# A change to a kernel

A Trainium2 kernel in raw Bass. Each change is traced through the code before it is run; then its result is given, and at the end why.

## The inputs

From the reference program:

~~~python
kernel_name = 'mk_gnn_resnorm_d2_gnn_r8_9c9253'
~~~

The reference program's inputs, by name, type and shape:

~~~text
x: float32 [2500, 256]
src: int32 [82500]
dst: int32 [82500]
edge_attr_3: float32 [82500, 3]
edge_attr_64: float32 [82500, 64]
edge_attr_8: float32 [82500, 8]
edge_weight: float32 [82500]
L0_gnn_fc_w1: float32 [8, 64]
L0_gnn_fc_w2: float32 [64, 320]
L0_gnn_lin_w0: float32 [64, 64]
L0_gnn_lin_w1: float32 [64, 64]
L1_gnn_Wq: float32 [256, 256]
L1_gnn_bq: float32 [256]
L1_gnn_Wk: float32 [256, 256]
L1_gnn_bk: float32 [256]
L1_gnn_Wv: float32 [256, 256]
L1_gnn_bv: float32 [256]
L1_gnn_We: float32 [64, 32]
L1_gnn_be: float32 [32]
L1_gnn_Wo: float32 [256, 256]
L1_gnn_bo: float32 [256]
L1_gnn_ln1_g: float32 [256]
L1_gnn_ln1_b: float32 [256]
L1_gnn_ln2_g: float32 [256]
L1_gnn_ln2_b: float32 [256]
L1_gnn_W1: float32 [256, 1024]
L1_gnn_b1: float32 [1024]
L1_gnn_W2: float32 [1024, 256]
L1_gnn_b2: float32 [256]
L1_gnn_alpha: float32 [1]
L1_gnn_beta: float32 [1]
~~~

## The kernel

This version passes the check below. Parts that the changes do not touch are left out, as marked.

~~~python
from contextlib import ExitStack
import numpy as np
import concourse.bass as bass
from concourse import mybir
F32 = mybir.dt.float32
BF16 = mybir.dt.bfloat16
I32 = mybir.dt.int32
ALU = mybir.AluOpType
ACT = mybir.ActivationFunctionType
AX = mybir.AxisListType
P = 128
NODES = 2500
EDGES = 82500
MUL = 64
D = 4 * MUL
# ... lines 16 to 22 left out
FT = FF // 128
EPS = 1e-5
AVG_NEIGH = 16.0
WINDOWS = -(-NODES // P)
# ... lines 27 to 41 left out
FAR = 4096.0
NEG = -1.0e30
FIRST = -3.0e38
# ... lines 45 to 50 stand in the diff
GROUPS = EDGES_PAD // GROUP
ROW = DH + 2
HEAD = DH + 1
# ... lines 54 to 60 stand in the diff
class Held:
    pass
def step_of(nc, eng, code_row, i):
    code = eng.value_load(code_row[0:1, bass.ds(i, 1)], min_val=0, max_val=(SUPERS - 1) * SPAN + IDLE)
    sc = nc.s_assert_within(eng.snap(code // SPAN), 0, SUPERS - 1,
                            skip_runtime_bounds_check_because="a step's code holds a super-chunk's number")
    w = nc.s_assert_within(eng.snap(code % SPAN), 0, IDLE,
                           skip_runtime_bounds_check_because="a step's code holds a window's number")
    return sc, w
def one_hots(dve, g, out, sc, w):
    nodes = g.iota_node[:, bass.ds(w * (P // 2), P)].rearrange("p (a n) -> p a n", a=1).broadcast_to([P, CHUNKS, P])
    receivers = g.rec[:, bass.ds(sc * CHUNKS, CHUNKS), 0:1].broadcast_to([P, CHUNKS, P])
    return dve.tensor_tensor(out, nodes, receivers, ALU.is_equal)
def stage_tables(nc, g):
    with ExitStack() as ctx:
        def sb(name, shape, dt=F32):
            return ctx.enter_context(nc.sbuf_tensor(name, shape, dt))
# ... lines 78 to 92 left out
        has = sb("has", [P, 2])
# ... lines 94 to 96 left out
        after = sb("after", [P, 2])
# ... lines 98 to 102 left out
        total = sb("total", [1, 2])
# ... lines 104 to 131 left out
        t_lin = g.lasting.enter_context(nc.semaphore("t_lin"))
# ... lines 133 to 180 left out
        def _(act):
# ... lines 182 to 184 left out
            act.activation(length[:], length[:], ACT.Sqrt).then_inc(t_act, 1)
# ... lines 186 to 219 left out
        def _(dve):
            done = [0]
            def then(ins):
                done[0] += 1
                ins.then_inc(t_dve, 1)
                dve.wait_ge(t_dve, done[0])
# ... lines 226 to 284 left out
            with dve.Fori(0, blocks) as b:
                steps = iota_step[:, bass.ds(b * 512, 512)]
                for c in range(2):
                    dve.tensor_scalar(from_first[:, c, :], steps, first[:, c:c + 1], None, ALU.is_ge).then_inc(t_from, 1)
                    dve.wait_ge(t_from, b * 2 + c + 1)
                    ins = dve.scalar_tensor_tensor(member[:, c, :], steps, after[:, c:c + 1], from_first[:, c, :],
# ... lines 291 to 295 left out
                dve.reciprocal(inv_len[:], longer[:]).then_inc(t_code, 1)
# ... lines 297 to 303 left out
                dve.tensor_copy(g.code[:, bass.ds(b * 512, 512)], code_t[:]).then_inc(t_code, 1)
# ... lines 305 to 308 left out
def stage_messages(nc, g):
    with ExitStack() as ctx:
        def sb(name, shape, dt=F32):
            return ctx.enter_context(nc.sbuf_tensor(name, shape, dt))
# ... lines 313 to 325 left out
        m_snd = [g.lasting.enter_context(nc.semaphore(f"m_snd{u}")) for u in range(TURN)]
# ... lines 327 to 340 left out
        def _(sp):
# ... lines 342 to 344 left out
            def load(i, u):
# ... lines 346 to 348 left out
                sp.dma_start(emb[at:at + 2 * NB, u // 2 % 2, :],
                             g.emb_t[:, bass.ds(sc * (SUPER // 2), SUPER // 2)]).then_inc(m_emb[u % 2], 16)
# ... lines 351 to 356 left out
        def _(pool):
            turns = pool.value_load(g.turns[0:1, 0:1], min_val=0, max_val=MAX_TURNS)
            def senders(i, u):
                sc, _w = step_of(nc, pool, g.code, i)
                pool.wait_ge(m_prod, i + 1)
                pool.tensor_copy(idx[:, u, :], g.src_i[:, bass.ds(sc * CHUNKS, CHUNKS)]).then_inc(m_idx, 1)
            def gather(i, u):
                pool.wait_ge(m_idx, i + 1)
                pool.sem_inc(g.asked, 1)
                for c in range(CHUNKS):
                    pool.indirect_dma_start(
                        out=feat[:, u, c, 0, :, :].rearrange("p a b -> p (a b)"), out_offset=None, in_=g.x_rows,
                        in_offset=bass.IndirectOffsetOnAxis(ap=idx[:, u, c:c + 1], axis=0),
# ... lines 370 to 379 left out
        def _(act):
            turns = act.value_load(g.turns[0:1, 0:1], min_val=0, max_val=MAX_TURNS)
            def prepare(i, u, landed):
                sc, _w = step_of(nc, act, g.code, i)
                act.activation(rec_a[:, u % 2, :, :], g.rec[:, bass.ds(sc * CHUNKS, CHUNKS), :],
                               ACT.Copy).then_inc(m_reca, 1)
# ... lines 386 to 494 left out
def stage_order(nc, g):
    with ExitStack() as ctx:
        def sb(name, shape, dt=F32):
            return ctx.enter_context(nc.sbuf_tensor(name, shape, dt))
# ... lines 499 to 508 left out
        within = sb("within", [P, WINDOWS])
# ... lines 510 to 592 left out
            def then(ins):
                done[0] += 1
                ins.then_inc(r_dve, 1)
                dve.wait_ge(r_dve, done[0])
# ... lines 597 to 644 left out
def stage_project(nc, g):
    SETS = GROUPS // 2 + 1
    APART = GROUPS - SETS
    with ExitStack() as ctx:
        def sb(name, shape, dt=F32):
            return ctx.enter_context(nc.sbuf_tensor(name, shape, dt))
        w_qkv = sb("w_qkv", [P, 2, 3 * D])
        bias = sb("bias", [P, 3 * D])
# ... lines 653 to 662 left out
        mv = sb("mv", [P, 2, 2])
        dev = sb("dev", [P, 2])
        rstd = sb("rstd", [P, 2])
        eps = sb("eps", [P, 1])
# ... lines 667 to 672 left out
        to = sb("to2", [P, 2], I32)
# ... lines 674 to 687 left out
        p_x1put = g.lasting.enter_context(nc.semaphore("p_x1put"))
        p_qput = g.lasting.enter_context(nc.semaphore("p_qput"))
# ... lines 690 to 712 left out
        p_place = g.lasting.enter_context(nc.semaphore("p_place"))
        p_info = g.lasting.enter_context(nc.semaphore("p_info"))
        block = ctx.enter_context(nc.Block())
        @block.sync
        def _(sp):
# ... lines 718 to 726 left out
            def window(w, u, last):
                sp.wait_ge(p_xn, w + 1)
                sp.dma_start(xw[:, u, :], g.x_rows[bass.ds(w * P + 2 * P, P), :]).then_inc(p_x[u], 16)
# ... lines 730 to 771 left out
        def _(pool):
            for w in range(WINDOWS):
                pool.indirect_dma_start(
                    out=g.info, out_offset=bass.IndirectOffsetOnAxis(ap=g.rank_i[:, w:w + 1], axis=0),
                    in_=g.info_s[:, w, :], in_offset=None).then_inc(p_place, 16)
            pool.wait_ge(p_place, 16 * WINDOWS)
            pool.dma_start(g.info_p[:], g.info.rearrange("(w p) c -> p w c", p=P)).then_inc(p_info, 16)
            def put_x1(w, u):
                pool.tensor_copy(to[:, u:u + 1], g.rank_i[:, bass.ds(w, 1)]).then_inc(p_to, 1)
# ... lines 781 to 783 left out
                pool.indirect_dma_start(
                    out=g.x1_rows, out_offset=bass.IndirectOffsetOnAxis(ap=to[:, u:u + 1], axis=0),
                    in_=x1[:, u, :], in_offset=None).then_inc(p_x1put, 16)
            def put_q(w, u):
                pool.wait_ge(p_q, w + 2)
                pool.sem_inc(g.asked, 1)
                pool.indirect_dma_start(
                    out=g.q_rows, out_offset=bass.IndirectOffsetOnAxis(ap=to[:, u:u + 1], axis=0),
                    in_=q[:, u, :], in_offset=None).then_inc(p_qput, 16)
# ... lines 793 to 811 left out
        def _(act):
# ... lines 813 to 815 left out
            def set_out(w):
# ... lines 817 to 821 left out
                act.activation(beside[half:, :], g.sums[half:, bass.ds(w * 2, 1), 0:D].rearrange("p a d -> p (a d)"),
                               ACT.Copy).then_inc(p_agg, 1)
            def sums_out(w):
                act.wait_ge(p_turn, w + 2)
                act.activation(agg_t[:].rearrange("p a b -> p (a b)"), ps_a[:, 0:D], ACT.Copy).then_inc(p_aggt, 1)
            def deviations(w):
                for n in range(2):
                    act.wait_ge(p_stat, w * 2 + n + 1)
                    act.activation(dev[:, n:n + 1], mv[:, n, 1:2], ACT.Sqrt, bias=eps[:]).then_inc(p_dev, 1)
            def edge_data(s, u):
                pair = bass.ds(s, APART + 1)
                act.activation(rows[:, u, :, :, DH], ew_g[:, pair, :][:, ::APART, :], ACT.Copy)
                act.activation(rows[:, u, :, :, DH + 1].bitcast(I32), src_g[:, pair, :][:, ::APART, :],
                               ACT.Copy).then_inc(p_rows, 1)
# ... lines 836 to 841 left out
            with act.Fori(0, WINDOWS // 2) as t:
                for u in range(2):
# ... lines 844 to 846 left out
                    for k in range(2):
                        ins = act.activation(xn_t[:, k, :], ps_n[:, k * P:(k + 1) * P], ACT.Identity,
                                             bias=shift[:, k:k + 1], scale=gain[:, k:k + 1])
# ... lines 850 to 904 left out
        def _(dve):
# ... lines 906 to 911 left out
            dve.memset(eps[:], EPS).then_inc(p_zero, 1)
# ... lines 913 to 915 left out
            def norms(w, u, landed):
                link = [w * NORMS]
                def then(ins):
                    link[0] = link[0] + 1
                    ins.then_inc(p_norm, 1)
                    dve.wait_ge(p_norm, link[0])
# ... lines 922 to 925 left out
                for n, (of, to) in enumerate(((y[:], x1[:, u, :]), (x1[:, u, :], xn[:]))):
                    then(dve.bn_stats(stats[:, n, :], of))
                    dve.memset(spare[:], 0.0)
                    dve.bn_aggr(mv[:, n, :], stats[:, n, :]).then_inc(p_stat, 1)
# ... lines 930 to 945 left out
            dve.tensor_scalar(bias[:, 0:D], bias[:, 0:D], float(DH) ** -0.5, None, ALU.mult).then_inc(p_bias, 1)
# ... lines 947 to 965 left out
def stage_attend(nc, g):
    with ExitStack() as ctx:
        def sb(name, shape, dt=F32):
            return ctx.enter_context(nc.sbuf_tensor(name, shape, dt))
# ... lines 970 to 972 left out
        after = sb("after2", [WINDOWS, 1])
        late = sb("late", [WINDOWS, 1])
        less = sb("less", [WINDOWS, 1])
        zero = sb("zero_d", [P, 1])
        total = sb("total2", [1, 1])
        total_i = sb("total_i2", [1, 1], I32)
        third = sb("third", [1, 1])
        third_i = sb("third_i", [1, 1], I32)
        whole_f = sb("whole_f", [1, 1])
# ... lines 982 to 984 left out
        node = sb("node_c", [P, 1])
# ... lines 986 to 1012 left out
        score = sb("score", [P, RING, SLOTS + 1, HEADS])
        beyond = sb("beyond", [P, RING, SLOTS])
# ... lines 1015 to 1021 left out
        att_t = sb("att_t", [P, 2, P])
        x1 = sb("x1", [P, D])
        xn = sb("xn5", [P, D])
        xn_t = sb("xn_t5", [P, 2, P])
# ... lines 1026 to 1033 stand in the diff
        rstd = sb("rstd5", [P, 2])
        eps = sb("eps5", [P, 1])
        spare = sb("spare5", [P, 1])
        ps_a = ctx.enter_context(nc.psum_tensor("ps_att", [P, 512], F32))
        ps_f = ctx.enter_context(nc.psum_tensor("ps_ff", [P, 512], F32))
        w_pe = ctx.enter_context(nc.semaphore("w_pe"))
        w_act = ctx.enter_context(nc.semaphore("w_act"))
# ... lines 1041 to 1047 stand in the diff
        v_edge = [g.lasting.enter_context(nc.semaphore(f"v_edge{u}")) for u in range(RING)]
        v_kv = [g.lasting.enter_context(nc.semaphore(f"v_kv{u}")) for u in range(RING)]
        v_used = ctx.enter_context(nc.semaphore("v_used"))
        v_read = ctx.enter_context(nc.semaphore("v_read"))
        v_own = ctx.enter_context(nc.semaphore("v_own"))
        v_old = ctx.enter_context(nc.semaphore("v_old"))
# ... lines 1054 to 1058 left out
        v_sum = ctx.enter_context(nc.semaphore("v_sum"))
# ... lines 1060 to 1062 left out
        v_asked_pool = ctx.enter_context(nc.semaphore("v_asked_pool"))
# ... lines 1064 to 1077 left out
        d_base = g.lasting.enter_context(nc.semaphore("d_base"))
        d_pos = ctx.enter_context(nc.semaphore("d_pos"))
        d_put = g.lasting.enter_context(nc.semaphore("d_put"))
# ... lines 1081 to 1084 left out
        MAX_LAPS = MAX_STEPS // RING + 1
        HALF = SLOTS // 2
        LINKS = 5
# ... lines 1088 to 1090 left out
        def done_window(eng, i):
            return eng.value_load(g.lap_window[0:1, bass.ds(i, 1)], min_val=0, max_val=NOBODY)
        @block.sync
        def _(sp):
            sp.sem_inc(d_done, 1)
            chunks = sp.value_load(g.sort_chunks[0:1, 0:1], min_val=0, max_val=SORT_CHUNKS)
            with sp.Fori(0, chunks) as i:
                sp.wait_ge(d_done, i + 1)
                sp.dma_start(dst_c[:], g.dst_row[bass.ds(i * P + 1, P)].rearrange("(p a) -> p a", a=1)).then_inc(d_chunk, 16)
                sp.dma_start(row_c[:], g.rows[bass.ds(i * P, P), :]).then_inc(d_chunk, 16)
# ... lines 1101 to 1110 left out
            sp.wait_ge(v_const, 4)
            whole = sp.value_load(g.laps_but_one[0:1, 0:1], min_val=1, max_val=MAX_LAPS)
            with sp.Fori(0, whole) as t:
                out = done_window(sp, t + 2)
                sp.wait_ge(w_pe, t * 4 + 4)
                sp.dma_start(x1[:], g.x1_rows[bass.ds(out * P, P), :]).then_inc(w_x1, 16)
        @block.gpsimd
        def _(pool):
            chunks = pool.value_load(g.sort_chunks[0:1, 0:1], min_val=0, max_val=SORT_CHUNKS)
            with pool.Fori(0, chunks) as i:
                pool.wait_ge(d_node, i + 1)
                pool.sem_inc(g.asked, 1)
                pool.indirect_dma_start(
                    out=base[:], out_offset=None, in_=g.next_pos,
                    in_offset=bass.IndirectOffsetOnAxis(ap=node_i[:], axis=0)).then_inc(d_base, 16)
                pool.wait_ge(d_pos, i + 1)
                pool.sem_inc(g.asked, 1)
                pool.indirect_dma_start(
                    out=g.rows, out_offset=bass.IndirectOffsetOnAxis(ap=pos_i[:], axis=0),
                    in_=row_c[:], in_offset=None).then_inc(d_put, 16)
                pool.indirect_dma_start(
                    out=g.next_pos, out_offset=bass.IndirectOffsetOnAxis(ap=away[:], axis=0),
                    in_=pos[:], in_offset=None).then_inc(d_put, 16)
                pool.wait_ge(d_put, (i + 1) * 32)
                pool.sem_inc(d_done, 1)
# ... lines 1136 to 1142 stand in the diff
                    out=edge_f[:, u].rearrange("p s r -> p (s r)"), out_offset=None, in_=g.rows,
# ... lines 1144 to 1184 stand in the diff
            act.wait_ge(d_steps, 1)
            act.activation(g.acc[:], zero[:].rearrange("p (a b) -> p a b", a=1).broadcast_to([P, WINDOWS + 2, D + HEADS]),
                           ACT.Copy)
            act.wait_ge(v_const, 4)
            whole = act.value_load(g.laps_but_one[0:1, 0:1], min_val=1, max_val=MAX_LAPS)
            act.sem_inc(v_sum, 1)
            act.sem_inc(v_acc, BANKS - 1)
            def point(i, u, w):
                mine = g.state[:, bass.ds(w, 1), :].rearrange("p a c -> p (a c)")
                act.activation(now[:, u, :], mine, ACT.Copy).then_inc(v_now, 1)
                act.wait_ge(v_now, i * 2 + 1)
                act.sem_inc(v_asked_act, 1)
                act.activation(mine[:, 0:2], mine[:, 0:2], ACT.Identity, bias=eight[:])
                act.activation(mine[:, 2:3], none[:], ACT.Copy)
                act.activation(short[:], now[:, u, 0:1], ACT.Relu, scale=-1.0, bias=g.last_row[:]).then_inc(v_now, 1)
                act.wait_ge(v_now, i * 2 + 2)
                act.activation(at[:, u:u + 1], short[:], ACT.Identity, scale=-1.0, bias=g.last_row[:]).then_inc(v_at, 1)
# ... lines 1202 to 1204 left out
            def part(u, landed):
                act.wait_ge(v_edge[u], landed)
                act.activation(ps_q[:, u, 0, :].rearrange("p (s d) -> p s d", s=SLOTS), edge_f[:, u, :, 0:DH],
                               ACT.Copy).then_inc(v_query, 1)
            def old(u):
                act.activation(score[:, u, SLOTS, :], top[:, (u - 1) % RING, :], ACT.Identity,
                               bias=now[:, u, 2:3]).then_inc(v_old, 1)
            def keep(i, u):
                w = window_of(act, i)
                act.activation(g.acc[:, bass.ds(w, 1), :].rearrange("p a d -> p (a d)"), ps_o[:, u % BANKS, 0:HEADS * HEAD],
                               ACT.Copy).then_inc(v_acc, 1)
                act.wait_ge(v_acc, i + BANKS)
                act.sem_inc(v_asked_act, 1)
            def step(k, t, u, ahead, before):
                if u == 0:
                    before = window_of(act, k + LEAD + 1)
                w = window_of(act, k + RING + 1)
                act.wait_ge(v_old, k + 1)
                act.sem_inc(v_asked_act, 1)
                point(k + RING, u, w)
                act.wait_ge(v_arg, k + 1)
                act.activation(ps_q[:, u, 0, 0:SLOTS * HEADS].rearrange("p (s h) -> p s h", s=SLOTS),
                               score[:, u, 0:SLOTS, :], ACT.Exp).then_inc(v_exp, 1)
                weight = kv[:, u, :, D:].rearrange("p s (h d) -> p s h d", h=HEADS)[:, :, :, DH]
                act.activation(weight, score[:, u, 0:SLOTS, :], ACT.Exp)
                act.activation(fade[:, u, :], score[:, u, SLOTS, :], ACT.Exp).then_inc(v_fade, 1)
                old((u + 1) % RING)
                query((u + LEAD) % RING, before)
                if ahead:
                    part((u + 2) % RING, (t + (u + 2) // RING) * 16 + 16)
                act.wait_ge(v_kept, k + 1)
                act.sem_inc(v_asked_act, 1)
                keep(k, u - 1)
                return w
# ... lines 1239 to 1241 left out
            def normed_out(t):
                act.wait_ge(w_pe, t * 4 + 4)
                act.activation(y[:], ps_f[:, 0:D], ACT.Copy)
                for n in range(2):
                    act.activation(xn_t[:, n, :], ps_a[:, n * P:(n + 1) * P], ACT.Identity,
                                   bias=g.ln2_shift[:, n:n + 1], scale=g.ln2_gain[:, n:n + 1])
                act.activation(both[:], ps_a[:, D:], ACT.Copy).then_inc(w_act, 1)
            def attention_out(t):
                act.wait_ge(w_pe, t * 4 + 5)
# ... lines 1251 to 1253 left out
                ins.then_inc(w_act, 1)
            def deviations(t):
                act.wait_ge(w_pe, t * 4 + 6)
                for f in range(HALF, FT):
                    gelu(f)
                act.wait_ge(w_dve, t * 3 + 5)
                act.activation(dev[:], mv[:, :, 1], ACT.Sqrt, bias=eps[:]).then_inc(w_act, 1)
# ... lines 1261 to 1264 left out
                point(u, u, w)
            act.wait_ge(d_q, 32)
            act.sem_inc(v_asked_act, 1)
# ... lines 1268 to 1274 stand in the diff
                part(u, 16)
            with act.Fori(0, whole) as t:
                w = None
                for u, piece in enumerate((normed_out, attention_out, deviations, None)):
                    w = step(t * RING + u, t, u, True, w)
# ... lines 1280 to 1290 stand in the diff
            pe.wait_ge(d_steps, 2)
            pe.matmul(ps_a[0:WINDOWS, 0:1], g.upper[0:WINDOWS, 0:WINDOWS], steps[:], start=True, stop=True)
            pe.matmul(ps_a[0:1, 8:9], steps[:], g.ones[0:WINDOWS, 0:1], start=True, stop=True,
                      skip_group_check=True).then_inc(d_after, 1)
            pe.wait_ge(d_blocks, 1)
            blocks = pe.value_load(blocks_i[0:1, 0:1], min_val=1, max_val=STEP_TABLE // 512)
# ... lines 1297 to 1308 left out
            pe.wait_ge(v_const, 4)
            whole = pe.value_load(g.laps_but_one[0:1, 0:1], min_val=1, max_val=MAX_LAPS)
            pe.sem_inc(w_pe, 4)
            def step(k, u):
                pe.wait_ge(v_acc, k + 1)
                pe.wait_ge(v_fade, k + 1)
                out = ps_o[:, u % BANKS, 0:HEADS * HEAD]
                for half in range(2):
                    pe.wait_ge(v_msg, k * 2 + half + 1)
                    for s in range(half * HALF, (half + 1) * HALF):
                        mm = pe.matmul(out, g.ident[:], kv[:, u, s, D:], start=(s == 0), stop=False,
                                       skip_group_check=True)
                    mm.then_inc(v_used, 1)
                pe.wait_ge(v_kept, k + 1)
                pe.matmul(out, g.ident[:], kept[:, u % BANKS, :], start=False, stop=True,
                          skip_group_check=True).then_inc(v_sum, 1)
# ... lines 1325 to 1331 left out
            def turn_attention(t):
                pe.wait_ge(w_act, t * 3 + 1)
                hidden(range(HALF))
                pe.wait_ge(w_dve, t * 3 + 4)
                for n in range(2):
                    mm = pe.transpose(ps_a[:, n * P:(n + 1) * P], att[:, n * P:(n + 1) * P], g.ident[:])
                mm.then_inc(w_pe, 1)
            def project(t):
                pe.wait_ge(w_act, t * 3 + 2)
# ... lines 1341 to 1346 left out
                pe.matmul(ps_a[:, D:], g.ident[:], x1[:], start=False, stop=True,
                          skip_group_check=True).then_inc(w_pe, 1)
            def output(t):
                pe.matmul(ps_f[:, 0:D], g.ident[:], g.b_2[:], start=True, stop=False, skip_group_check=True)
                pe.matmul(ps_f[:, 0:D], g.ident[:], both[:], start=False, stop=False, skip_group_check=True)
                for f in range(FT):
                    mm = pe.matmul(ps_f[:, 0:D], gel[:, f, :], g.w_2[:, f, :], start=False, stop=(f == FT - 1),
                                   skip_group_check=True)
                return mm
            def outputs(t):
                pe.wait_ge(w_act, t * 3 + 3)
                output(t).then_inc(w_pe, 1)
            def turn_normed(t):
                pe.wait_ge(w_dve, t * 3 + 6)
                pe.matmul(ps_a[:, D:], g.ident[:], x1[:], start=False, stop=True, skip_group_check=True)
# ... lines 1362 to 1373 stand in the diff
            done = [0]
            def then(ins):
                done[0] += 1
                ins.then_inc(d_dve, 1)
                dve.wait_ge(d_dve, done[0])
            dve.memset(zero[:], 0.0).then_inc(d_steps, 1)
            dve.tensor_copy(g.ids[:, 0:WINDOWS], g.info_p[:, :, 0])
            dve.tensor_copy(g.ids[:, WINDOWS:WINDOWS + 1], g.info_p[:, WINDOWS - 1, 0:1])
            dve.tensor_copy(g.ids[:, NOBODY:NOBODY + 1], g.info_p[:, WINDOWS - 1, 0:1])
            dve.wait_ge(d_turn, 1)
            then(dve.tensor_reduce(most[:], ps_f[0:WINDOWS, 0:P], AX.X, ALU.max))
            then(dve.tensor_scalar(most[:], most[:], float(SLOTS - 1), None, ALU.add))
            then(dve.tensor_copy(most_i[:], most[:]))
            then(dve.tensor_scalar(most_i[:], most_i[:], SLOTS.bit_length() - 1, None, ALU.arith_shift_right))
# ... lines 1388 to 1393 left out
            dve.tensor_scalar(g.state[:, 0:WINDOWS, 1], g.info_p[:, :, 2], -1.0, None, ALU.mult)
            dve.tensor_scalar(g.has[:, 0:WINDOWS], g.info_p[:, :, 2], 1.0, None, ALU.min)
            dve.tensor_scalar(g.last_row[:], g.unsorted[:], float(EDGES_PAD), float(EDGES), ALU.mult, ALU.add)
# ... lines 1397 to 1410 stand in the diff
            then(dve.tensor_scalar(total_i[:], total_i[:], 9, None, ALU.arith_shift_right))
            then(dve.tensor_copy(blocks_f[:], total_i[:]))
            then(dve.tensor_scalar(blocks_f[:], blocks_f[:], 1.0, float(STEP_TABLE // 512), ALU.add, ALU.min))
            then(dve.tensor_scalar(late[:], g.node[0:WINDOWS, 0:1], 4.0, None, ALU.mult))
            then(dve.tensor_tensor(late[:], late[:], after[:], ALU.max))
            then(dve.tensor_scalar(late[:], late[:], 2.5, None, ALU.add))
            dve.tensor_scalar(less[:], g.node[0:WINDOWS, 0:1], float(NOBODY), None, ALU.subtract)
            dve.tensor_scalar(fours[:], g.count512[0:WINDOWS, 0:128], 4.0, None, ALU.mult)
            dve.memset(g.lap_window[:, 0:2], NOBODY)
            dve.memset(g.step_window[:, 0:1], WINDOWS)
            dve.tensor_copy(blocks_i[:], blocks_f[:]).then_inc(d_blocks, 1)
            dve.wait_ge(d_blocks, 1)
            blocks = dve.value_load(blocks_i[0:1, 0:1], min_val=1, max_val=STEP_TABLE // 512)
            with dve.Fori(0, blocks) as b:
                dve.tensor_scalar(past[:], g.count512[0:WINDOWS, :], after[:], None, ALU.is_ge).then_inc(d_past, 1)
                dve.tensor_scalar(lap[:], fours[:], late[:], None, ALU.subtract).then_inc(d_link, 1)
                dve.wait_ge(d_past, b * 2 + 1)
                dve.tensor_scalar(after[:], after[:], 512.0, None, ALU.subtract).then_inc(d_link, 1)
                dve.wait_ge(d_link, b * 6 + 1)
                dve.tensor_tensor(lap[:], lap[:], lap[:], ALU.mult).then_inc(d_link, 1)
                dve.tensor_scalar(late[:], late[:], 512.0, None, ALU.subtract).then_inc(d_link, 1)
                dve.wait_ge(d_link, b * 6 + 4)
                dve.tensor_scalar(lap[:], lap[:], 4.0, less[:], ALU.is_lt, ALU.mult).then_inc(d_past, 1)
                dve.wait_ge(d_win, b * 2 + 1)
                dve.tensor_copy(g.step_window[:, bass.ds(b * 512 + 1, 512)], ps_o[0:1, 0, :]).then_inc(d_link, 1)
# ... lines 1436 to 1439 left out
            dve.memset(eight[:], float(SLOTS)).then_inc(v_const, 1)
            dve.tensor_scalar(count1[:], g.count512[:, 0:SLOTS], 1.0, None, ALU.add).then_inc(v_const, 1)
            dve.memset(top[:], 0.0).then_inc(v_const, 1)
            dve.memset(none[:], 0.0).then_inc(v_const, 1)
# ... lines 1444 to 1447 left out
            with dve.Fori(0, chunks) as i:
                link = [i * PLACED]
                def step(ins):
                    link[0] = link[0] + 1
                    ins.then_inc(d_sort, 1)
                    dve.wait_ge(d_sort, link[0])
# ... lines 1454 to 1459 left out
                dve.tensor_scalar(diag[:], g.ident[:], node[:], None, ALU.mult).then_inc(d_diag, 1)
# ... lines 1461 to 1469 left out
                step(dve.tensor_copy(away[:], spot[:]))
                dve.wait_ge(d_base, (i + 1) * 16)
                step(dve.tensor_scalar(pos[:], base[:], rank[:], None, ALU.add))
                step(dve.tensor_copy(pos_i[:], pos[:, 0:1]))
                step(dve.tensor_scalar(pos[:], pos[:], 1.0, None, ALU.add))
# ... lines 1475 to 1477 left out
            whole = dve.value_load(g.laps_but_one[0:1, 0:1], min_val=1, max_val=MAX_LAPS)
            dve.memset(ps_o[:], 0.0).then_inc(v_const, 1)
            dve.memset(ps_a[:], 0.0).then_inc(v_const, 1)
            dve.memset(ps_f[:], 0.0).then_inc(v_const, 1)
# ... lines 1482 to 1491 stand in the diff
            dve.tensor_scalar(g.w_2[:], g.w_2[:], g.beta_s[:], None, ALU.mult).then_inc(v_const, 1)
            dve.tensor_scalar(g.b_2[:], g.b_2[:], g.beta_s[:], None, ALU.mult).then_inc(v_const, 1)
            def keys(k, t, u):
                dve.wait_ge(v_kv[u], (t + 1) * (16 * SLOTS))
                rows = kv[:, u, :, 0:D].rearrange("p s (h d) -> p s h d", h=HEADS)
                part = ps_q[:, u, 0, :].rearrange("p (s a d) -> p s a d", s=SLOTS, a=1)
                dve.wait_ge(v_query, k + 1)
                dve.tensor_tensor(rows, rows, part.broadcast_to([P, SLOTS, HEADS, DH]), ALU.add).then_inc(v_own, 1)
            def scores(k, u):
                rows = kv[:, u, :, 0:D]
                s = score[:, u, 0:SLOTS, :]
# ... lines 1503 to 1514 left out
                dve.sem_inc(v_read, 1)
# ... lines 1516 to 1519 left out
                dve.tensor_tensor(every, every, top[:, u:u + 1, :].broadcast_to([P, SLOTS + 1, HEADS]),
                                  ALU.subtract).then_inc(v_arg, 1)
            def values(k, u):
# ... lines 1523 to 1531 left out
                dve.wait_ge(v_sum, k + 1)
                dve.tensor_tensor(by_head(kept[:, u % BANKS, :]), by_head(ps_o[:, (u - 1) % BANKS, 0:HEADS * HEAD]),
                                  fade[:, u, :].rearrange("p (h d) -> p h d", d=1).broadcast_to([P, HEADS, HEAD]),
                                  ALU.mult).then_inc(v_kept, 1)
# ... lines 1536 to 1541 stand in the diff
                dve.reciprocal(den[:], den[:]).then_inc(w_link, 1)
                dve.wait_ge(w_link, t * LINKS + 2)
                dve.scalar_tensor_tensor(att[:].rearrange("p (h d) -> p h d", h=HEADS),
                                         heads[:, :, 0:DH], g.has[:, bass.ds(out, 1)],
                                         den[:].rearrange("p (h d) -> p h d", d=1).broadcast_to([P, HEADS, DH]),
                                         ALU.mult, ALU.mult).then_inc(w_dve, 1)
            def spread(t):
                dve.wait_ge(w_pe, t * 4 + 6)
                dve.bn_stats(stats[:, 0, :], ps_a[:, D:]).then_inc(w_link, 1)
# ... lines 1551 to 1565 stand in the diff
                dve.memset(spare[:], 0.0)
                dve.bn_aggr(mv[:, 1, :], stats[:, 1, :]).then_inc(w_dve, 1)
            keys(0, 0, 0)
            with dve.Fori(0, whole) as t:
                for u, piece in enumerate((divide, None, spread, norms)):
                    k = t * RING + u
                    scores(k, u)
                    keys(k + 1, t + (u + 1) // RING, (u + 1) % RING)
# ... lines 1574 to 1585 stand in the diff
    with ExitStack() as ctx:
        def sb(name, shape, dt=F32):
            return ctx.enter_context(nc.sbuf_tensor(name, shape, dt))
# ... lines 1589 to 1593 left out
        stats = sb("stats6", [P, 2, 6])
        mv = sb("mv6", [P, 2, 2])
        dev = sb("dev6", [P, 2])
        rstd = sb("rstd6", [P, 2])
        eps = sb("eps6", [P, 1])
# ... lines 1599 to 1602 left out
        res = sb("res6", [P, LEFT, D])
# ... lines 1604 to 1608 left out
        ps_f = ctx.enter_context(nc.psum_tensor("ps_f", [P, FT, P], F32))
        ps_y = ctx.enter_context(nc.psum_tensor("ps_y", [P, 512], F32))
        o_st = g.lasting.enter_context(nc.semaphore("o_st"))
# ... lines 1612 to 1630 left out
        block = ctx.enter_context(nc.Block())
        @block.sync
        def _(sp):
# ... lines 1634 to 1646 stand in the diff
                act.wait_ge(o_turn, w + 1)
                act.activation(att_t[:].rearrange("p a b -> p (a b)"), ps_a[:, 0:D], ACT.Copy).then_inc(o_attt, 1)
            def normed_out(w):
                act.wait_ge(o_turn2, w + 1)
                for k in range(2):
                    ins = act.activation(xn_t[:, k, :], ps_n[:, k * P:(k + 1) * P], ACT.Identity,
                                         bias=g.ln2_shift[:, k:k + 1], scale=g.ln2_gain[:, k:k + 1])
                ins.then_inc(o_xnt, 1)
            def gelu(w, half):
                act.wait_ge(o_ff, w * 2 + half + 1)
                for f in range(half * HALF, (half + 1) * HALF):
                    ins = act.activation(gel[:, f, :], ps_f[:, f, :], ACT.Gelu, bias=g.b1_s[:, f:f + 1])
                ins.then_inc(o_gel, 1)
            def deviation(n, w):
                act.wait_ge(o_stat[n], w + 1)
                act.activation(dev[:, n:n + 1], mv[:, n, 1:2], ACT.Sqrt, bias=eps[:]).then_inc(o_dev[n], 1)
# ... lines 1663 to 1666 left out
            for w in range(LEFT):
                more = w + 1 < LEFT
# ... lines 1669 to 1677 left out
        def _(pe):
# ... lines 1679 to 1707 left out
            for w in range(LEFT):
                more = w + 1 < LEFT
# ... lines 1710 to 1725 left out
        def _(dve):
            dve.sem_inc(o_read, 1)
            dve.memset(eps[:], EPS).then_inc(o_eps, 1)
            FIRST, LAST = 4, 3
            def norm(n, w, of, to, then):
                then(dve.bn_stats(stats[:, n, :], of))
                dve.memset(spare[:], 0.0)
                dve.bn_aggr(mv[:, n, :], stats[:, n, :]).then_inc(o_stat[n], 1)
# ... lines 1734 to 1736 left out
            def divide(w):
# ... lines 1738 to 1741 left out
                dve.reciprocal(den[:], den[:]).then_inc(o_den, 1)
# ... lines 1743 to 1749 left out
                def then(ins):
                    link[0] = link[0] + 1
                    ins.then_inc(o_first, 1)
                    dve.wait_ge(o_first, link[0])
# ... lines 1754 to 1763 left out
            for w in range(LEFT):
                u = w % 2
                link = [w * LAST]
                def then(ins):
                    link[0] = link[0] + 1
                    ins.then_inc(o_last, 1)
                    dve.wait_ge(o_last, link[0])
# ... lines 1771 to 1780 left out
                norm(1, w, y[:], res[:, w, :], then).then_inc(o_res, 1)
def build(nc, g):
# ... lines 1783 to 1790 left out
    with ExitStack() as ctx:
        g.lasting = ctx
        g.asked = ctx.enter_context(nc.semaphore("asked"))
        def sb(name, shape, dt=F32, within=ctx):
            return within.enter_context(nc.sbuf_tensor(name, shape, dt))
# ... lines 1796 to 1799 left out
        g.node = sb("node", [P, WINDOWS])
# ... lines 1801 to 1824 left out
        g.acc = sb("acc", [P, WINDOWS + 2, D + HEADS])
        g.ids = sb("ids", [P, WINDOWS + 2], I32)
        g.has = sb("has_edges", [P, WINDOWS + 2])
# ... lines 1828 to 1835 left out
        g.alpha_s = sb("alpha", [P, 1])
        g.beta_s = sb("beta", [P, 1])
        with ExitStack() as queries:
            g.q = sb("q", [P, WINDOWS + 1, D], within=queries)
            g.state = sb("state", [P, WINDOWS + 1, 3], within=queries)
            g.last_row = sb("last_row", [P, 1], within=queries)
            g.laps = sb("laps", [1, 1], I32, within=queries)
            g.laps_but_one = sb("laps_but_one", [1, 1], I32, within=queries)
            g.step_window = sb("step_window", [1, STEP_TABLE + 1], I32, within=queries)
            g.lap_window = sb("lap_window", [1, STEP_TABLE // 4 + 2], I32, within=queries)
            stage_attend(nc, g)
        stage_output(nc, g)
def by_edge(a, fill):
# ... lines 1849 to 1932 left out
~~~

## The check

Each version is built for the chip and then run in the instruction-level simulator with its race detector on. The run must end, and the outputs must be finite and agree with the reference within bounds. A version can fail by a data race, a semaphore race, a deadlock, NaN or inf, wrong values, a read of memory that it has not written, or a refusal by the build. The simulator fills memory that was never written with NaN and refuses most reads of bytes that still belong to an earlier tile.

## Change 1, to the kernel above

~~~diff
--- before.py
+++ after.py
@@ -45,6 +45,7 @@
 TINY = 1.0e-30
 SLOTS = 8
 RING = 4
+TAIL = 2
 BANKS = 2
 PARTNERS = 16
 GROUP = PARTNERS * P
@@ -54,7 +55,7 @@
 KV = D + HEADS * HEAD
 STEP_TABLE = 512 * 21
 MAX_STEPS = (EDGES + SLOTS - 1) // SLOTS + WINDOWS
-LAPPED = 15
+LAPPED = 17
 NOBODY = WINDOWS + 1
 SORT_CHUNKS = -(-EDGES // P)
 BINS = P
@@ -1026,8 +1027,6 @@
         both = sb("both", [P, D])
         gel = sb("gel", [P, FT, P])
         y = sb("y5", [P, D])
-        res = sb("res", [P, D])
-        to = sb("to5", [P, 1], I32)
         stats = sb("stats5", [P, 2, 6])
         mv = sb("mv5", [P, 2, 2])
         dev = sb("dev5", [P, 2])
@@ -1041,7 +1040,7 @@
         w_dve = ctx.enter_context(nc.semaphore("w_dve"))
         w_link = ctx.enter_context(nc.semaphore("w_link"))
         w_x1 = ctx.enter_context(nc.semaphore("w_x1"))
-        w_put = g.lasting.enter_context(nc.semaphore("w_put"))
+        w_res = ctx.enter_context(nc.semaphore("w_res"))
         v_const = ctx.enter_context(nc.semaphore("v_const"))
         v_now = ctx.enter_context(nc.semaphore("v_now"))
         v_at = ctx.enter_context(nc.semaphore("v_at"))
@@ -1136,7 +1135,6 @@
             pool.sem_inc(v_used, 2 * RING)
             pool.sem_inc(v_read, RING - 1)
             pool.wait_ge(v_const, 4)
-            laps = pool.value_load(g.laps[0:1, 0:1], min_val=1, max_val=MAX_LAPS)
             whole = pool.value_load(g.laps_but_one[0:1, 0:1], min_val=1, max_val=MAX_LAPS)
             def edges(u):
                 pool.indirect_dma_start(
@@ -1144,41 +1142,33 @@
                     in_offset=bass.IndirectOffsetOnAxis(ap=at[:, u:u + 1], axis=0)).then_inc(v_edge[u], 16)
             pool.wait_ge(v_at, 1)
             edges(0)
-            def step(t, u):
+            def step(t, u, more=True):
                 k = t * RING + u
                 pool.wait_ge(v_edge[u], t * 16 + 16)
                 pool.wait_ge(v_used, k * 2 + 1)
                 pool.sem_inc(v_asked_pool, 1)
                 for s in range(SLOTS):
                     if s == SLOTS // 2:
-                        pool.wait_ge(v_at, k + 2)
-                        pool.wait_ge(v_read, k + 1)
-                        pool.sem_inc(v_asked_pool, 1)
-                        edges((u + 1) % RING)
+                        if more:
+                            pool.wait_ge(v_at, k + 2)
+                            pool.wait_ge(v_read, k + 1)
+                            pool.sem_inc(v_asked_pool, 1)
+                            edges((u + 1) % RING)
                         pool.wait_ge(v_used, k * 2 + 2)
                         pool.sem_inc(v_asked_pool, 1)
                     pool.indirect_dma_start(
                         out=kv[:, u, s, :], out_offset=None, in_=g.kv_rows,
                         in_offset=bass.IndirectOffsetOnAxis(ap=edge[:, u, s, DH + 1:DH + 2], axis=0),
                     ).then_inc(v_kv[u], 16)
-            def put(t):
-                pool.wait_ge(w_dve, t * 3 + 3)
-                pool.sem_inc(v_asked_pool, 1)
-                pool.indirect_dma_start(
-                    out=g.out, out_offset=bass.IndirectOffsetOnAxis(ap=to[:], axis=0),
-                    in_=res[:], in_offset=None).then_inc(w_put, 16)
             with pool.Fori(0, whole) as t:
                 for u in range(RING):
                     step(t, u)
-                    if u == RING - 1:
-                        put(t)
+            for u in range(TAIL):
+                step(whole, u, u + 1 < TAIL)
             for u in range(RING):
-                step(whole, u)
-            pool.wait_ge(w_put, whole * 16)
-            pool.wait_ge(v_edge[0], laps * 16 + 16)
-            for u in range(RING):
-                pool.wait_ge(v_edge[u], laps * 16)
-                pool.wait_ge(v_kv[u], laps * (16 * SLOTS))
+                rounds = whole + 1 if u < TAIL else whole
+                pool.wait_ge(v_edge[u], rounds * 16)
+                pool.wait_ge(v_kv[u], rounds * (16 * SLOTS))
             pool.sem_inc(v_asked_pool, 1)
         @block.scalar
         def _(act):
@@ -1268,7 +1258,7 @@
             for u in range(LEAD):
                 query(u, heads[u])
             act.wait_ge(d_w, 16 * 10)
-            act.wait_ge(v_const, 12)
+            act.wait_ge(v_const, 10)
             act.sem_inc(v_asked_act, 1)
             old(0)
             for u in range(2):
@@ -1280,11 +1270,16 @@
                     if piece:
                         piece(t)
             w = None
-            for u in range(RING):
-                w = step(whole * RING + u, whole, u, u < RING - 2, w)
-            act.wait_ge(v_sum, whole * RING + RING + 1)
+            for u in range(TAIL):
+                w = step(whole * RING + u, whole, u, False, w)
+                if u == 0:
+                    act.wait_ge(w_pe, whole * 4 + 4)
+                    act.activation(y[:], ps_f[:, 0:D], ACT.Copy)
+            act.wait_ge(w_dve, whole * 3 + 3)
+            act.activation(dev[:, 1:2], mv[:, 1, 1:2], ACT.Sqrt, bias=eps[:]).then_inc(w_act, 1)
+            act.wait_ge(v_sum, whole * RING + TAIL + 1)
             act.sem_inc(v_asked_act, 1)
-            keep(whole * RING + RING, RING - 1)
+            keep(whole * RING + TAIL, TAIL - 1)
         @block.tensor
         def _(pe):
             pe.transpose(ps_f[0:WINDOWS, 0:P], g.info_p[:, :, 2], g.ident[:]).then_inc(d_turn, 1)
@@ -1362,12 +1357,12 @@
                 for n in range(2):
                     mm = pe.transpose(ps_a[:, n * P:(n + 1) * P], xn[:, n * P:(n + 1) * P], g.ident[:])
                 mm.then_inc(w_pe, 1)
-            pe.wait_ge(v_const, 16)
+            pe.wait_ge(v_const, 14)
             with pe.Fori(0, whole) as t:
                 for u, piece in enumerate((turn_attention, project, outputs, turn_normed)):
                     step(t * RING + u, u)
                     piece(t)
-            for u in range(RING):
+            for u in range(TAIL):
                 step(whole * RING + u, u)
         @block.vector
         def _(dve):
@@ -1397,14 +1392,12 @@
             dve.wait_ge(d_after, 1)
             then(dve.tensor_copy(after[:], ps_a[0:WINDOWS, 0:1]))
             then(dve.tensor_copy(total[:], ps_a[0:1, 8:9]))
-            then(dve.tensor_scalar(third[:], total[:], 1.0, 1.0 / RING, ALU.add, ALU.mult))
+            then(dve.tensor_scalar(third[:], total[:], 1.0 - TAIL, 1.0 / RING, ALU.add, ALU.mult))
             then(dve.tensor_copy(third_i[:], third[:]))
             then(dve.tensor_copy(third[:], third_i[:]))
-            then(dve.tensor_scalar(whole_f[:], third[:], float(RING), None, ALU.mult))
+            then(dve.tensor_scalar(whole_f[:], third[:], float(RING), float(TAIL), ALU.mult, ALU.add))
             then(dve.tensor_tensor(whole_f[:], whole_f[:], total[:], ALU.is_lt))
             then(dve.tensor_tensor(third[:], third[:], whole_f[:], ALU.add))
-            then(dve.tensor_copy(g.laps[:], third[:]))
-            then(dve.tensor_scalar(third[:], third[:], 1.0, None, ALU.subtract))
             then(dve.tensor_copy(g.laps_but_one[:], third[:]))
             then(dve.tensor_scalar(total[:], total[:], float(2 * RING + 2), None, ALU.add))
             then(dve.tensor_copy(total_i[:], total[:]))
@@ -1482,10 +1475,9 @@
             dve.memset(y[:], 0.0).then_inc(v_const, 1)
             dve.memset(mv[:], 0.0).then_inc(v_const, 1)
             dve.memset(eps[:], EPS).then_inc(v_const, 1)
-            dve.memset(res[:], 0.0).then_inc(v_const, 1)
-            dve.tensor_copy(to[:], g.ids[:, NOBODY:NOBODY + 1]).then_inc(v_const, 1)
-            dve.wait_ge(v_const, 12)
+            dve.wait_ge(v_const, 10)
             dve.sem_inc(w_dve, 3)
+            dve.sem_inc(w_res, 1)
             dve.wait_ge(d_w, 16 * 10)
             dve.tensor_scalar(g.w_o[:], g.w_o[:], g.alpha_s[:], None, ALU.mult).then_inc(v_const, 1)
             dve.tensor_scalar(g.b_o[:], g.b_o[:], g.alpha_s[:], None, ALU.mult).then_inc(v_const, 1)
@@ -1536,6 +1528,7 @@
             def divide(t):
                 out = done_window(dve, t + 2)
                 heads = g.acc[:, bass.ds(out, 1), :].rearrange("p a (h d) -> p (a h) d", h=HEADS)
+                dve.wait_ge(w_res, t + 1)
                 dve.wait_ge(v_acc, t * RING + 1)
                 dve.tensor_scalar(den[:], heads[:, :, DH], TINY, None, ALU.max).then_inc(w_link, 1)
                 dve.wait_ge(w_link, t * LINKS + 1)
@@ -1551,15 +1544,16 @@
                 dve.wait_ge(w_link, t * LINKS + 3)
                 dve.memset(spare[:], 0.0)
                 dve.bn_aggr(mv[:, 0, :], stats[:, 0, :]).then_inc(w_dve, 1)
+            def finished(out):
+                kept_row = g.acc[:, bass.ds(out, 1), 0:D].rearrange("p a d -> p (a d)")
+                dve.tensor_scalar(kept_row, y[:], mv[:, 1, 0:1], rstd[:, 1:2], ALU.subtract, ALU.mult).then_inc(w_res, 1)
             def norms(t):
                 out = done_window(dve, t)
                 dve.wait_ge(w_act, t * 3 + 3)
                 dve.reciprocal(rstd[:], dev[:]).then_inc(w_link, 1)
                 dve.wait_ge(w_link, t * LINKS + 4)
                 dve.tensor_scalar(xn[:], ps_a[:, D:], mv[:, 0, 0:1], rstd[:, 0:1], ALU.subtract, ALU.mult)
-                dve.wait_ge(w_put, t * 16 + 16)
-                dve.tensor_scalar(res[:], y[:], mv[:, 1, 0:1], rstd[:, 1:2], ALU.subtract, ALU.mult)
-                dve.tensor_copy(to[:], g.ids[:, bass.ds(out, 1)])
+                finished(out)
                 dve.wait_ge(w_pe, t * 4 + 7)
                 dve.bn_stats(stats[:, 1, :], ps_f[:, 0:D]).then_inc(w_link, 1)
                 dve.wait_ge(w_link, t * LINKS + 5)
@@ -1574,12 +1568,17 @@
                     values(k, u)
                     if piece:
                         piece(t)
-            for u in range(RING):
+            for u in range(TAIL):
                 k = whole * RING + u
                 scores(k, u)
-                if u + 1 < RING:
+                if u + 1 < TAIL:
                     keys(k + 1, whole, u + 1)
                 values(k, u)
+            out = done_window(dve, whole)
+            dve.wait_ge(w_act, whole * 3 + 1)
+            dve.reciprocal(rstd[:, 1:2], dev[:, 1:2]).then_inc(w_link, 1)
+            dve.wait_ge(w_link, whole * LINKS + 1)
+            finished(out)
 def stage_output(nc, g):
     LEFT = WINDOWS - LAPPED
     HALF = FT // 2
@@ -1634,13 +1633,17 @@
             sp.dma_start(x1[:], g.x1_rows[LAPPED * P:WINDOWS * P, :].rearrange("(w p) d -> p w d", p=P)).then_inc(o_x1, 16)
         @block.gpsimd
         def _(pool):
+            for w in range(LAPPED):
+                pool.indirect_dma_start(
+                    out=g.out, out_offset=bass.IndirectOffsetOnAxis(ap=g.ids[:, w:w + 1], axis=0),
+                    in_=g.acc[:, w, 0:D], in_offset=None).then_inc(o_st, 16)
             for w in range(LEFT):
                 pool.wait_ge(o_res, w + 1)
                 pool.sem_inc(g.asked, 1)
                 pool.indirect_dma_start(
                     out=g.out, out_offset=bass.IndirectOffsetOnAxis(ap=g.ids[:, LAPPED + w:LAPPED + w + 1], axis=0),
                     in_=res[:, w, :], in_offset=None).then_inc(o_st, 16)
-            pool.wait_ge(o_st, LEFT * 16)
+            pool.wait_ge(o_st, WINDOWS * 16)
         @block.scalar
         def _(act):
             def attention_out(w):
~~~

### Trace

1. The hunks, in order.
- `TAIL = 2` is added and `LAPPED` goes from 15 to 17, so `LEFT` goes from 5 to 3.
- `res` and `to5` go. `w_put` gives way to `w_res`.
- Pool: the `laps` load, `put` and the last `w_put` wait go. The tail has `TAIL` steps, with `more` false on the last. The final waits use `rounds`.
- Scalar: `v_const` 12 becomes 10. The tail is shortened and gains a copy to `y`, a Sqrt into `dev[:, 1:2]` and a `w_act` increment.
- Tensor: `v_const` 16 becomes 14, and the tail has `TAIL` steps.
- Vector: new lap arithmetic, `v_const` 10, a seed of `w_res`, `finished` writing into `g.acc`, and a finishing sequence after the tail.
- `stage_output`: 17 scatters from `g.acc`, and a final wait for `WINDOWS * 16`.

2. Lap arithmetic. `third = (total - 1)/4` goes to an integer, and one is added if `4*third + 2 < total`. For total 4m+2: m+0.25 gives m, and the sum is not smaller, so m. For 4m+3: m+0.5 gives m (corrected to m+1) or m+1. For 4m+4: m or m+1, ending at m+1. For 4m+5: m+1. So `4*whole + 2 >= total` and total lies in 4·whole-1 to 4·whole+2, whatever the rounding. All steps are covered.

3. `v_const`. The increments are eight, count1, top, none (4), three PSUM memsets (7), then y, mv, eps (10). The four weight scalings give 14. Both waits fit.

4. Pool tail. `edges(0)` runs once up front and once per lap at u=3, so whole+1. `edges(1)` runs whole times in laps and once in tail step 0, so whole+1. Slots 2 and 3 get whole. The key/value gathers give slots 0 and 1 whole+1 rounds and the others whole. `rounds` matches each. ACT's `part(1)` at step 4·whole-1 needs `v_edge[1]` at (whole+1)·16, which Pool supplies in tail step 0 under `more` true. No later `part` runs, as `ahead` is false. No deadlock.

5. Tail of ACT and PE. PE adds one per step to `v_sum`, which ACT seeds with 1, reaching 4·whole+3, the value `whole * RING + TAIL + 1` asks. `keep(..., TAIL - 1)` reads bank 1, which step 4·whole+1 wrote. That matches.

6. Feed-forward finish. `w_pe` is seeded 4 and gains 4 a lap, so 4·whole+4 is `turn_normed(whole-1)`. That one waited for `w_dve` at 3·whole+3, the last `bn_aggr`, which stands behind DVE's last read of `y`. ACT's write of `y` is therefore ordered. `w_dve` at 3·whole+3 (seed 3 plus 3 a lap) also orders the Sqrt of `mv`. `w_act` gains 3 a lap and one here, giving 3·whole+1 as DVE waits. `w_link` gains 2+1+2=5 a lap, so 5·whole+1 is the new reciprocal. The `y` copy precedes the signalled Sqrt on ACT, whose queue the Trainium skill (PSUM) calls strict FIFO; the passing `normed_out` signals `y` the same way.

7. `w_res`. The seed is 1, and `divide(t)` waits for t+1: t=0 passes, t=1 needs one `finished`, t=whole-1 needs whole-1 of them. So `divide(t)` sees the `g.acc` row written in lap t-1 complete. This matters for row `NOBODY` = 21, which is now overwritten and read again. Reading that row in `divide(t)` before `finished(t)` writes it is closed through `w_dve`, PE, `w_act` and the `t * 3 + 3` wait.

8. Does row 21, no longer zero, produce infinities? A negative den clamps to 1e-30, whose reciprocal is 1e30. The formula is (heads × `g.has[:, 21]`) × den, giving 0 if `has` there is 0. The line writing `has` beyond `WINDOWS` is left out, so this stays a residual doubt.

9. Which window finishes when? From `late = max(4w, after) + 2.5` and the test `< 4`, window w belongs to lap number j = floor(after/4)+1 when `after` dominates. With the two leading `NOBODY` entries, `divide(t)` takes j=t, consistent with `v_acc >= 4t+1` (after up to 4t-1). The exact placement line is left out. `norms(t)` finishes j=t-2, and the new tail with `done_window(dve, whole)` finishes j=whole-2, the window whose output sits in `ps_f`. So exactly windows with after <= 4·whole-9 are finished.

10. Question: are those exactly windows 0 to 16? Window 16 needs the steps of windows 17 to 19 to be at least total-(4·whole-9), at most 11. Window 17 must not finish, since its accumulator would be overwritten before `stage_output` divides it again; steps of windows 18 and 19 must be at most 7 to be safe on every residue. Mean degree is 33. If ranking is by falling degree and edges are random (both lines left out), the top degrees of windows 17, 18 and 19 are near 26, 25 and 22, giving 4, 4 and 3 steps: 11 and 7. Both bounds hold exactly. The old limit for windows 15 to 19 was 17. Window 18 at degree 24 would break it for one residue; the margin is thin.

11. Two windows in one lap would sum to a wrong index. Windows of at least 4 steps have distinct j. Windows 18 and 19 may share j=whole, which is never divided. Closed under the same estimate.

12. `keep` versus `finished` on `g.acc`: ACT writes the row of a current window, DVE a row finished two laps earlier. The rows differ.

13. Output scatters. `g.acc[:, w, 0:D]` is SBUF with partitions in dim 0, legal for a Pool DMA. They start after the attend block ends; the last `finished` signals `w_res` without a waiter, so the block boundary must close it, as it must for all memory handed between stages. `o_st` gets 17+3=20 times 16 = `WINDOWS * 16`. Each window is scattered once. `x1` loads rows from `LAPPED * P` for 3 windows, matching `LEFT`.

14. Forecast. Counts all agree. The riskiest new access is the in-place write of `g.acc`, ordered by `dve.wait_ge(w_res, t + 1)` and bounded by the step distribution of step 10. What remains doubtful is data-dependent and would show as wrong values; a pass is more likely.

Verdict before the run: it passes the check (chance of passing: 73 in 100).

### Result

The version produced NaN or inf.

~~~text
NonfiniteError: stats6 has 256 nonfinite elements, 33.33333333333333%
~~~

## Trying a fix

Step 10 holds the fault: window 17 or 18 likely finishes in the laps. `stage_output` then divides normalised rows; negative denominators clamp to 1e-30. In `stats6`, 256 is two of six columns on 128 partitions, squares likely overflowing. The lap table must name only windows below `LAPPED`, whatever the degrees.

~~~diff
--- before.py
+++ after.py
@@ -1405,8 +1405,9 @@
             then(dve.tensor_copy(blocks_f[:], total_i[:]))
             then(dve.tensor_scalar(blocks_f[:], blocks_f[:], 1.0, float(STEP_TABLE // 512), ALU.add, ALU.min))
+            then(dve.tensor_scalar(late[:], g.node[0:WINDOWS, 0:1], float(NOBODY), None, ALU.subtract))
+            then(dve.tensor_scalar(less[:], g.node[0:WINDOWS, 0:1], float(LAPPED), late[:], ALU.is_lt, ALU.mult))
             then(dve.tensor_scalar(late[:], g.node[0:WINDOWS, 0:1], 4.0, None, ALU.mult))
             then(dve.tensor_tensor(late[:], late[:], after[:], ALU.max))
             then(dve.tensor_scalar(late[:], late[:], 2.5, None, ALU.add))
-            dve.tensor_scalar(less[:], g.node[0:WINDOWS, 0:1], float(NOBODY), None, ALU.subtract)
             dve.tensor_scalar(fours[:], g.count512[0:WINDOWS, 0:128], 4.0, None, ALU.mult)
             dve.memset(g.lap_window[:, 0:2], NOBODY)
~~~

Windows 17 to 19 now add zero to the lap table, so their laps name `NOBODY` and `finished` cannot overwrite their sums. The new steps are ordered by `then`, which counts for itself. If 17 or 18 finished before, window 16 did too, since `late` never falls with the window. The remaining risks are the left-out `has` of row 21, and an output scatter or block boundary that the first fault hid. Chance of passing: 77 in 100.

The patched version passed the check.

The pass confirms that keeping windows from 17 on out of the lap table cures the fault; the patched version was not run on a chip. The two added `then` waits were not tested alone. "negative denominators clamp to 1e-30" guesses at a left-out line of `stage_output`. That `stage_output` divides rows of `g.acc`, and that a zero in `less` makes the lap table name `NOBODY`, also rest on left-out lines. The run does not print which windows finished in the laps. Nothing of the change is given up. What remains: window 16 must still finish and no two windows below 17 may share a lap, both of which rest on degrees, and `g.laps` looks unused.

## Why change 1 failed

The rule comes from the code: a raw accumulator row that a later stage reads must not be overwritten before that read. `finished(out)` writes `g.acc[:, bass.ds(out, 1), 0:D]`, and each head occupies `DH + 1` columns, so head denominators are among the columns replaced. `less` had no limit at `LAPPED`, so any window done early enough was a target.

The kernel before the change wrote a separate `res` and left `g.acc` intact, so finishing extra windows only repeated an output. A chip would get wrong or nonfinite values too, since this is plain dataflow.

The trace in hindsight. Step 10 went wrong. It named the exact hazard, "Window 17 must not finish, since its accumulator would be overwritten", then closed it with "Both bounds hold exactly". That closure assumed top degrees near 26, 25 and 22, and so 4, 4 and 3 steps, with falling order. None of this was computed from an input.

By the trace's own arithmetic a window finishes when `after <= 4·whole-9`, and `total` ranges from 4·whole-1 to 4·whole+2. So 8 to 11 steps after window 17, depending on the residue, are enough to finish it. The estimate of 7 left no spare step. The break that the trace did name, window 18 at degree 24, is one step fewer and concerns window 16; it did not weigh one step more, which finishes window 17 for one residue.

Step 11 closed its case with the same estimate. The printed code already showed nothing that enforces the upper bound: `less` covers all windows, `norms` and the final `finished(out)` have no `LAPPED` test, and the change removed `res`. The patched version passed with that limit put into `less`. Step 14 ranked the matter as a doubt below a pass. Step 8 looked at the 1e30 reciprocal only for row 21, not for rows that `stage_output` divides.

To carry over. When a change writes results in place over data that a later stage still reads for some indices, look for a line, or a bound that holds for every allowed input, that keeps the writer off those indices. A split constant such as `LAPPED`, backed only by an estimate of the data, does not do so.
